# A change to a kernel

A Trainium2 kernel in raw Bass. Each change is traced through the code before it is run; then its result is given, and at the end why.

## The inputs

From the reference program:

~~~python
kernel_name = 'mk_adaln_ffn_d1_seqx_r4_f74301'
_drawn_inputs = setup_inputs
def setup_inputs(seed: int=0):
    np.random.seed(seed)
    _w = jnp.asarray
    def _rec_inputs():
        import jax
        import jax.numpy as jnp
        _rk = jax.random.key(seed)
        x = -1.394e-06 + 0.9999 * jax.random.normal(jax.random.fold_in(_rk, 1), (16, 256, 512), jnp.float32)
        _lenS = 256 - jax.random.randint(jax.random.fold_in(_rk, 7), (16,), 0, max(1, 256 // 4) + 1, jnp.int32)
        _lenS2 = 256 - jax.random.randint(jax.random.fold_in(_rk, 8), (16,), 0, max(1, 256 // 4) + 1, jnp.int32)
        cond_2048 = -0.00499425 + 1.0058 * jax.random.normal(jax.random.fold_in(_rk, 11), (16, 512), jnp.float32)
        return (x, cond_2048)
    x, cond_2048 = _rec_inputs()
    def _L0_cond_setup():
        import jax, jax.numpy as jnp
        import numpy as np
        B, T, D = (16, 128, 512)
        key = jax.random.key(seed)
        k0, k1, k2, k3 = jax.random.split(key, 4)
        scale = 1.0 / np.sqrt(D)
        return {'initial_state': jax.random.normal(k0, (B, D), jnp.float32), 'inputs': jax.random.normal(k1, (B, T, D), jnp.float32), 'W_ih': jax.random.normal(k2, (D, 3 * D), jnp.float32) * scale, 'W_hh': jax.random.normal(k3, (D, 3 * D), jnp.float32) * scale, 'b_ih': jnp.zeros((3 * D,), jnp.float32), 'b_hh': jnp.zeros((3 * D,), jnp.float32)}
    _L0_cond_all = _L0_cond_setup()
    _L0_cond_in = {k: v for k, v in _L0_cond_all.items() if k in ('W_ih', 'W_hh', 'b_ih', 'b_hh')}
    del _L0_cond_all
    def _L0_ffn_setup():
        import jax, jax.numpy as jnp
        import numpy as np
        IN_F, OUT_F = (512, 512)
        N_EXPERTS, RANK, TOP_K = (8, 128, 2)
        key = jax.random.key(seed)
        k_x, k_r, k_a, k_b = jax.random.split(key, 4)
        hidden_states = jax.random.normal(k_x, (4, 1024, IN_F), dtype=jnp.float32)
        router_w = jax.random.normal(k_r, (IN_F, N_EXPERTS), dtype=jnp.float32) * IN_F ** (-0.5)
        Wa = jax.random.normal(k_a, (N_EXPERTS, IN_F, RANK), dtype=jnp.float32) * IN_F ** (-0.5)
        Wb = jax.random.normal(k_b, (N_EXPERTS, RANK, OUT_F), dtype=jnp.float32) * RANK ** (-0.5)
        return {'hidden_states': hidden_states, 'router_w': router_w, 'Wa': Wa, 'Wb': Wb}
    _L0_ffn_all = _L0_ffn_setup()
    _L0_ffn_in = {k: v for k, v in _L0_ffn_all.items() if k in ('router_w', 'Wa', 'Wb')}
    del _L0_ffn_all
    return {'x': x, 'cond_2048': cond_2048, 'L0_cond_W_ih': _L0_cond_in['W_ih'], 'L0_cond_W_hh': _L0_cond_in['W_hh'], 'L0_cond_b_ih': _L0_cond_in['b_ih'], 'L0_cond_b_hh': _L0_cond_in['b_hh'], 'L0_ffn_router_w': _L0_ffn_in['router_w'], 'L0_ffn_Wa': _L0_ffn_in['Wa'], 'L0_ffn_Wb': _L0_ffn_in['Wb']}
def setup_inputs(seed=0):
    import zlib
    import numpy as np
    out = dict(_drawn_inputs(seed))
    spreads = {'L0_cond_b_ih': (0.0, 0.1), 'L0_cond_b_hh': (0.0, 0.1)}
    factors = {}
    for name, (base, spread) in spreads.items():
        noise = np.random.default_rng([zlib.crc32(name.encode()), seed]).standard_normal(out[name].shape)
        drawn = base * np.exp(spread * noise) if base else spread * noise
        out[name] = jnp.asarray(drawn.astype(out[name].dtype))
    for name, factor in factors.items():
        out[name] = (out[name] * factor).astype(out[name].dtype)
    return out
~~~

## The kernel

This version passes the check below. Parts that the changes do not touch are left out, as marked.

~~~python
from contextlib import ExitStack
import concourse.bass as bass
from concourse import mybir
F32 = mybir.dt.float32
F16 = mybir.dt.float16
BF16 = mybir.dt.bfloat16
U32 = mybir.dt.uint32
ALU = mybir.AluOpType
ACT = mybir.ActivationFunctionType
P = 128
PART_SCALE = 128.0
PROD_SCALE = PART_SCALE * PART_SCALE
TERMS = ((0, 0), (0, 1), (1, 0))
NORM_FLOOR = 1e-12
HN, RG, ZG = 0, 1, 2
def wait(eng, sem, value):
    if value > 0:
        eng.wait_ge(sem, value)
def gru_moe_kernel(nc, x, cond, W_ih, W_hh, b_ih, b_hh, router_w, Wa, Wb, out):
    B, T, D = x.shape
    NE, _, R = Wa.shape
    K = D // P
    S = P // B
    NB = T // S
    DOWN, SPLIT, ADD = S + 1, S + 1, S + 6
    YB = 6
    FIRST = 3
# ... lines 28 to 30 left out
    with ExitStack() as ctx:
        def sb(name, shape, dt=F32):
            return ctx.enter_context(nc.sbuf_tensor(name, shape, dt))
        def ps(name, shape):
            return ctx.enter_context(nc.psum_tensor(name, shape, F32))
        def sem(name):
            return ctx.enter_context(nc.semaphore(name))
# ... lines 38 to 40 left out
        hh_place = whh32[:, :, :, :, :].rearrange("p k g j c -> p (k g j c)")
# ... lines 42 to 46 left out
        wx = sb("wx", [P, 2, K, K, 2 * P], F16)
        win = sb("win", [P, 2, K, K, P], F16)
        wa = sb("wa", [P, 2, K, NE, R], F16)
        wb = sb("wb", [P, 2, NE, D], F16)
        rw = sb("rw", [P, 2, K, NE], F16)
        bias_h = sb("bias_h", [P, 3, P])
        bias_i = sb("bias_i", [P, 2, P])
        bias_sums = sb("bias_sums", [P, 2 * P])
        spread_rows = sb("spread_rows", [P, P])
        step_rows = sb("step_rows", [P, 2])
        bias_n = sb("bias_n", [P, K])
        bias_n_scaled = sb("bias_n_scaled", [P, K])
        ones = sb("ones", [P, 1])
        root_pow = sb("root_pow", [P, 1])
# ... lines 61 to 64 left out
        XIN, XS = 5, 3
        cond_sb = sb("cond_sb", [P, P])
        cond_t = sb("cond_t", [P, K, 32])
        xin = sb("xin", [P, XIN, D])
        x128 = sb("x128", [P, D])
        xh = sb("xh", [P, 2, 2, D], F16)
        xs = sb("xs", [P, XS, 2, K, P], F16)
        gi_n = sb("gi_n", [P, 2, K, P])
        HB = 3
        st = sb("st", [P, K, 32], F16)
        hparts = sb("hparts", [P, HB, K, S, 32], F16)
        hist = sb("hist", [P, HB, K, S, B])
        tr = sb("tr", [P, 3 * K, 32])
        pre = sb("pre", [P, 3, K, B])
        rr = sb("rr", [P, K * B])
# ... lines 80 to 106 left out
        gates = [ps(f"gates{i}", [P, 4 * P]) for i in range(2)]
        pairs = [ps(f"pairs{i}", [P, 4 * P]) for i in range(2)]
        nbank = ps("nbank", [P, 4 * P])
        ybank = ps("ybank", [P, 4 * P])
        obanks = [ps(f"obank{i}", [P, 4 * P]) for i in range(2)]
        LAST, LEFT = T - S, T - ADD
        last_o = pairs + obanks + gates[0:1]
        first_banks = [obanks[0], ybank, obanks[0]]
        def n_at(b, m):
            return (gates[1], obanks[1], nbank, obanks[0])[m] if b == 0 else nbank
        def z_at(n):
            return gates[(n + 1) % 2][:, 2 * P:3 * P]
        def y_at(m):
            return nbank[:, 2 * P:3 * P] if m % 2 else ybank[:, 0:P]
        def router_at(f):
            return (ybank if f < NB - 1 else gates[1])[:, P:P + NE + 1]
        def o_at(m):
            return obanks[m % 2] if m < LEFT else last_o[(m - LEFT) % len(last_o)]
# ... lines 125 to 130 left out
        bias_kept = sem("bias_kept")
        bias_put = sem("bias_put")
# ... lines 133 to 138 left out
        weights_split = sem("weights_split")
# ... lines 140 to 143 left out
        cond_turned = sem("cond_turned")
        xhi_ready = sem("xhi_ready")
        x_scaled = sem("x_scaled")
        xlo_begun = sem("xlo_begun")
        xlo_ready = sem("xlo_ready")
        x_turned = [sem(f"x{i}_turned") for i in range(2)]
        pair_done = sem("pair_done")
        primed = sem("primed")
        seeded = sem("seeded")
        gi_done = sem("gi_done")
        gi_ready = sem("gi_ready")
        z_seeded = sem("z_seeded")
        rh_done = sem("rh_done")
# ... lines 157 to 169 left out
        both_parts_ready = sem("both_parts_ready")
# ... lines 171 to 189 left out
        N_CONST = 18
        def upper_half(part):
            return sqs[:, part, :].bitcast(BF16).rearrange("p (c h) -> p c h", h=2)[:, :, 1]
        SQ_STEPS, TOP_STEPS, RN_STEPS, COMB_STEPS = 4, 2, 2, 4
        SPLITS = []
        def split_ih(k):
            for g in range(2):
                src = wih32[:, k, g, :].rearrange("p (j c) -> p j c", j=K)
                parts = [wx[:, p, k, :, g * P:(g + 1) * P] for p in range(2)]
                SPLITS.append((wih_loaded[k], 16, src, parts[0], [(src, parts[0], parts[1])]))
            src = wih32[:, k, 2, :]
            parts = [win[:, p, k, :, :] for p in range(2)]
            src = src.rearrange("p (q m) -> p m q", m=K)
            SPLITS.append((wih_loaded[k], 16, src, parts[0], [(src, parts[0], parts[1])]))
        def split_hh(k):
            for g, col in ((0, RG), (1, ZG), (2, HN)):
                src = whh32[:, k, g, :, :]
                parts = [whh[:, p, k, :, col * P:(col + 1) * P] for p in range(2)]
                SPLITS.append((whh_loaded[k], 16, src, parts[0], [(src, parts[0], parts[1])]))
        for k in range(K):
            split_ih(k)
        N_IH_SPLITS = len(SPLITS)
        for k in range(K):
            split_hh(k)
        N_GRU_SPLITS = len(SPLITS)
        def half_of(half):
            return slice(half * NE // 2, (half + 1) * NE // 2)
        def split_wa(half):
            for k in range(K):
                src = wa32[k][:, half_of(half), :]
                parts = [wa[:, p, k, half_of(half), :] for p in range(2)]
                SPLITS.append((wa_loaded[half][k], 16, src, parts[0], [(src, parts[0], parts[1])]))
        def split_wb(e):
            src = wb32[:, e, :]
            SPLITS.append((wb_loaded[e], 16, src, wb[:, 0, e, :], [(src, wb[:, 0, e, :], wb[:, 1, e, :])]))
        SPLITS.append((rw_loaded, 16, rw32[:, :, :], rw[:, 0, :, :],
                       [(rw32[:, :, :], rw[:, 0, :, :], rw[:, 1, :, :])]))
        N_RW_SPLITS = len(SPLITS)
        wb_split_at, wa_split_at = {}, {}
        for half in range(2):
            split_wa(half)
            wa_split_at[half * NE // 2] = len(SPLITS)
        for e in range(NE):
            split_wb(e)
            wb_split_at[e] = len(SPLITS)
        def splits_before(n):
            return sum(len(SPLITS[i][4]) for i in range(n))
        X_AT = 5
        LEAD = 2
        def past(n):
            return n // S % HB
        block = ctx.enter_context(nc.Block())
        @block.sync
        def _(sp):
            def load_first(b):
                sp.dma_start(xin[:, b % XIN, :], x_blocks[b]).then_inc(first_loaded[b], 16)
            def load_x(b, half):
                wait(sp, acc_done, (b - XIN) * NE + 1)
                sp.dma_start(xin[half * P // 2:(half + 1) * P // 2, b % XIN, :],
                             x_blocks[b, half * S // 2:(half + 1) * S // 2]).then_inc(xin_loaded[b % 2], 16)
            def turn_x(b, part, half):
                ks = slice(half * K // 2, (half + 1) * K // 2)
                sp.dma_start_transpose(xs[:, b % XS, part, ks, :], xh[:, b % 2, part, half * D // 2:(half + 1) * D // 2]
                                       ).then_inc(x_turned[b % 2], 16)
            def store(f, half):
                sp.wait_ge(acc_done, (f + 1) * NE)
                sp.dma_start(out_blocks[f, half * S // 2:(half + 1) * S // 2], outb[half * P // 2:(half + 1) * P // 2, :]
                             ).then_inc(out_sent, 16)
            def load_hh(k):
                sp.dma_start(whh32[:, k, :, :, :].rearrange("p g j c -> p (g j c)"),
                             W_hh.rearrange("(p k) n -> k p n", k=K)[k]).then_inc(whh_loaded[k], 16)
            def load_late(i):
                if i < 2 * K:
                    half, k = i // K, i % K
                    if i == K // 2:
                        sp.wait_ge(weights_split, splits_before(N_GRU_SPLITS))
                    sp.dma_start(wa32[k][:, half_of(half), :], Wa[half_of(half)].rearrange("e (p k) r -> k p e r", k=K)[k]
                                 ).then_inc(wa_loaded[half][k], 16)
                else:
                    e = i - 2 * K
                    sp.dma_start(wb32[:, e, :], Wb[e]).then_inc(wb_loaded[e], 16)
            def beside(n):
                i, s = n // S, n % S
                sp.wait_ge(h_ready, n + 1)
                if LEAD + n < 2 * K + NE:
                    load_late(LEAD + n)
                if n in (1, 2):
                    load_x(FIRST, n - 1)
                if 1 <= i and i + 2 < NB:
                    b = i + 2
                    if s == 0:
                        sp.wait_ge(xhi_ready, b + 1)
                        wait(sp, pair_done, S // 2 * (b - XS + 1))
                        wait(sp, gi_done, K * (b - XS + 1))
                        turn_x(b, 0, 0)
                    if s == 1:
                        turn_x(b, 0, 1)
                    if s == 2:
                        sp.wait_ge(xlo_begun, b + 1 - FIRST)
                        turn_x(b, 1, 0)
                    if s == 5:
                        sp.wait_ge(xlo_ready, b + 1)
                        turn_x(b, 1, 1)
                if 1 <= i and i + 3 < NB and s in (3, 4):
                    load_x(i + 3, s - 3)
                if 2 <= i and s in (6, 7):
                    store(i - 2, s - 6)
            sp.wait_ge(consts_ready, 2)
            groups = "(g j c) -> j g c"
            sp.dma_start(bias_h[0:P:32, HN, :], b_hh[2 * D:3 * D].rearrange("(j c) -> j c", j=K)).then_inc(bias_loaded, 16)
            sp.dma_start(bias_h[0:P:32, RG:ZG + 1, :], b_hh[0:2 * D].rearrange(groups, g=2, j=K)).then_inc(bias_loaded, 16)
            sp.dma_start(bias_i[0:P:32, :, :], b_ih[0:2 * D].rearrange(groups, g=2, j=K)).then_inc(bias_loaded, 16)
            for j in range(K):
# ... lines 303 to 322 left out
        def _(pool):
# ... lines 324 to 346 left out
            def split_x(b, half, n):
                of = slice(half * D // 2, (half + 1) * D // 2)
                pool.wait_ge(xhi_ready, b + 1)
                pool.wait_ge(x_scaled, b - 2)
                pool.wait_ge(both_parts_ready, 2 * (n + 2))
                low = nc.gpsimd.tensor_tensor(xh[:, b % 2, 1, of], x128[:, of], xh[:, b % 2, 0, of], ALU.subtract)
                low.then_inc(xlo_ready if half else xlo_begun, 1)
            def fold_squares(f, n):
                pool.wait_ge(sq_ready, f + 1)
                if n < T:
                    pool.wait_ge(both_parts_ready, 2 * (n + 2))
                nc.gpsimd.tensor_tensor(sq2[:, :], sq[:, 0:2 * P], sq[:, 2 * P:4 * P], ALU.add).then_inc(sq_step, 1)
            def add_squares(f, n):
                pool.wait_ge(sq_step, f * SQ_STEPS + 1)
                wait(pool, logits_done, f)
                if n < T:
                    pool.wait_ge(both_parts_ready, 2 * (n + 2))
                nc.gpsimd.tensor_tensor(sqs[:, 0, :], sq2[:, 0:P], sq2[:, P:2 * P], ALU.add).then_inc(sq_step, 1)
            def less_upper_half(f, part):
                pool.wait_ge(sq_step, f * SQ_STEPS + 2 + part)
                nc.gpsimd.tensor_tensor(sqs[:, part + 1, :], sqs[:, part, :], upper_half(part), ALU.subtract
                                        ).then_inc(sq_step, 1)
            def low_y(m):
                pool.wait_ge(yhi_ready, m + 1)
                pool.wait_ge(y32_ready, m + 1)
                wait(pool, o_done, m - YB + 1)
                nc.gpsimd.tensor_tensor(y[:, m % YB, 1, :], y32[:, :], y[:, m % YB, 0, :], ALU.subtract
                                        ).then_inc(ylo_ready, 1)
            def invert_norm(f):
                r0, most = f * RN_STEPS, NORM_FLOOR * PROD_SCALE
                pool.wait_ge(router_read, f + 1)
                nc.gpsimd.tensor_scalar(normf[:, :], router[:, NE:NE + 1], PROD_SCALE, most * most, ALU.mult, ALU.max
                                        ).then_inc(rnorm_step, 1)
                pool.wait_ge(rnorm_step, r0 + 1)
                wait(pool, wt_ready, f)
                nc.gpsimd.tensor_tensor(rnorm[:, :], normf[:, :], root_pow[:, :], ALU.pow).then_inc(rnorm_step, 1)
            def gaps(f):
                pool.wait_ge(top_step, f * TOP_STEPS + 1)
                wait(pool, wt_ready, f)
                nc.gpsimd.tensor_tensor(gap[:, 0:1], top[:, 0:1], top[:, 1:2], ALU.subtract).then_inc(gap_ready, 1)
                nc.gpsimd.tensor_tensor(gap[:, 1:2], top[:, 1:2], top[:, 0:1], ALU.subtract).then_inc(gap_ready, 1)
                pool.wait_ge(top_step, (f + 1) * TOP_STEPS)
                nc.gpsimd.tensor_copy(top_no[:, :], top_at[:, :]).then_inc(gap_ready, 1)
            def combine(f):
                c0 = f * COMB_STEPS
                pool.wait_ge(wt_ready, f + 1)
                nc.gpsimd.tensor_scalar(wts[:, :], wt[:, :], 1 / PROD_SCALE, None, ALU.mult).then_inc(comb_step, 1)
                pool.wait_ge(comb_step, c0 + 1)
                pool.wait_ge(gap_ready, 3 * (f + 1))
                for t in range(2):
                    nc.gpsimd.tensor_scalar(pick[:, t, :], expert_no[:, :], top_no[:, t:t + 1], wts[:, t:t + 1],
                                            ALU.is_equal, ALU.mult).then_inc(comb_step, 1)
                pool.wait_ge(comb_step, c0 + 3)
                wait(pool, acc_done, f * NE)
                nc.gpsimd.tensor_tensor(comb[:, :], pick[:, 0, :], pick[:, 1, :], ALU.add).then_inc(comb_step, 1)
            def prepare_state():
                pool.wait_ge(cond_turned, 1)
                nc.gpsimd.tensor_scalar(hist[:, past(-1), :, S - 1, :], cond_t[:, :, 0:B], PART_SCALE, None, ALU.mult
                                        ).then_inc(h_ready, 1)
                pool.wait_ge(h_ready, 1)
                pool.wait_ge(primed, 2)
                nc.gpsimd.tensor_copy(st[:, :, 0:B], hist[:, past(-1), :, S - 1, :]).then_inc(hhi_ready, 1)
                pool.wait_ge(bias_n_loaded, 16)
                nc.gpsimd.tensor_scalar(bias_n_scaled[:, :], bias_n[:, :], PROD_SCALE, None, ALU.mult
                                        ).then_inc(bias_n_ready, 1)
            prepare_state()
            def beside(n):
                i, s = n // S, n % S
                if s == 1 and 1 <= i:
                    fold_squares(i - 1, n)
                if s == 2 and 1 <= i:
                    add_squares(i - 1, n)
                    less_upper_half(i - 1, 0)
                if s == 3 and 1 <= i:
                    less_upper_half(i - 1, 1)
                if s in (0, 4) and 1 <= i and i + 2 < NB:
                    split_x(i + 2, s // 4, n)
                if 0 <= n - SPLIT:
                    low_y(n - SPLIT)
                if s == 3 and 1 <= i:
                    invert_norm(i - 1)
                    gaps(i - 1)
                if s == 4 and 1 <= i:
                    combine(i - 1)
# ... lines 431 to 447 left out
        def _(act):
# ... lines 449 to 453 left out
            def split_weights(n):
                loaded, count, src, hi, _ = SPLITS[n]
                act.wait_ge(loaded, count)
                nc.scalar.activation(hi, src, ACT.Copy, scale=PART_SCALE).then_inc(hi_split, 1)
            def split_first(b):
                act.wait_ge(first_turned, b + 1)
                nc.scalar.activation(xs[:, b, 0, :, :].rearrange("p k t -> p (k t)"), first_banks[b][:, :], ACT.Copy,
                                     scale=PART_SCALE).then_inc(xhi_ready, 1)
            def split_x(b):
                act.wait_ge(xin_loaded[b % 2], 32 * ((b - FIRST) // 2 + 1))
                wait(act, x_turned[b % 2], 64 * ((b - FIRST) // 2))
                nc.scalar.activation(xh[:, b % 2, 0, :], xin[:, b % XIN, :], ACT.Copy, scale=PART_SCALE
                                     ).then_inc(xhi_ready, 1)
            def scale_x(b):
                wait(act, xlo_ready, b)
                nc.scalar.activation(x128[:, :], xin[:, b % XIN, :], ACT.Copy, scale=PART_SCALE).then_inc(x_scaled, 1)
            def seed(n):
                q = n % 2
                act.wait_ge(pair_done, n // 2 + 1)
                wait(act, rh_turned, n - 1)
                wait(act, z_turned, n - 2)
                if n == 1:
                    act.wait_ge(gi_ready, 1)
                    act.wait_ge(z_turned, 1)
                nc.scalar.activation(gates[n % 2][:, 0:2 * P], pairs[n // 2 % 2][:, 0:2 * P], ACT.Copy,
                                     scale=step_rows[:, q:q + 1]).then_inc(seeded, 1)
            def seed_z(n):
                q = n % 2
                act.wait_ge(pair_done, n // 2 + 1)
                wait(act, rh_turned, n)
                wait(act, z_turned, n - 1)
                if n == 0:
                    act.wait_ge(gi_ready, 1)
                nc.scalar.activation(z_at(n), pairs[n // 2 % 2][:, 2 * P:3 * P], ACT.Copy,
                                     scale=step_rows[:, q:q + 1]).then_inc(z_seeded, 1)
            def keep_biases():
                act.wait_ge(bias_done, 1)
                nc.scalar.activation(bias_sums[:, :], pairs[1][:, P:3 * P], ACT.Copy).then_inc(bias_kept, 1)
            def put_biases(p):
                act.wait_ge(z_seeded, 2 * (p - 1))
                nc.scalar.activation(pairs[p % 2][:, P:3 * P], bias_sums[:, :], ACT.Copy).then_inc(bias_put, 1)
            def add_gi_bias(b, m):
                act.wait_ge(gi_done, K * b + m + 1)
                if b >= 2:
                    act.wait_ge(y_done, (b - 2) * NE + 2 * m + 2)
                nc.scalar.activation(gi_n[:, b % 2, m, :], n_at(b, m)[:, 0:P], ACT.Identity,
                                     bias=bias_n_scaled[:, m:m + 1]).then_inc(gi_ready, 1)
            def copy_high(n):
                act.wait_ge(hhi_ready, n + 2)
                nc.scalar.activation(hparts[:, past(n), :, n % S, 0:B], st[:, :, 0:B], ACT.Copy
                                     ).then_inc(both_parts_ready, 1)
            def gru_step(n):
                act.wait_ge(rh_summed, n + 1)
                nc.scalar.activation(rr[:, :], pre[:, RG, :, :].rearrange("p k b -> p (k b)"), ACT.Sigmoid,
                                     scale=1 / PROD_SCALE).then_inc(r_ready, 1)
                act.wait_ge(z_summed, n + 1)
                zpre = pre[:, ZG, :, :].rearrange("p k b -> p (k b)")
                nc.scalar.activation(zz[:, :, :].rearrange("p k b -> p (k b)"), zpre, ACT.Sigmoid,
                                     scale=1 / PROD_SCALE).then_inc(z_ready, 1)
                nc.scalar.activation(omz[:, :], zpre, ACT.Sigmoid, scale=-1 / PROD_SCALE)
                act.wait_ge(npre_ready, n + 1)
# ... lines 515 to 520 left out
            def square(f):
                wait(act, sq_step, (f - 1) * SQ_STEPS + 1)
                act.wait_ge(h_ready, (f + 1) * S + 1)
                nc.scalar.activation(sq[:, :], hist[:, f % HB, :, :, :].rearrange("p k s b -> p (k s b)"), ACT.Square
                                     ).then_inc(sq_ready, 1)
            def gather_states(f, part):
                act.wait_ge(both_parts_ready, 2 * ((f + 1) * S + 1))
                wait(act, logits_done, f)
                nc.scalar.activation(hf[:, part, :, :].rearrange("p k (s b) -> p (k s) b", b=B),
                                     hparts[:, f % HB, :, :, part * B:(part + 1) * B].rearrange(
                                         "p k s b -> p (k s) b"), ACT.Copy).then_inc(hf_ready, 1)
            def read_router(f):
                act.wait_ge(logits_done, f + 1)
                wait(act, top_step, f * TOP_STEPS)
                wait(act, rnorm_step, f * RN_STEPS)
                nc.scalar.activation(router[:, :], router_at(f), ACT.Copy).then_inc(router_read, 1)
            def weigh(f):
                act.wait_ge(rnorm_step, (f + 1) * RN_STEPS)
                act.wait_ge(gap_ready, 3 * f + 2)
                wait(act, comb_step, f * COMB_STEPS)
                nc.scalar.activation(wt[:, :], gap[:, :], ACT.Sigmoid, scale=rnorm[:, :]).then_inc(wt_ready, 1)
            def split_y(m):
                act.wait_ge(y_done, m + 1)
                wait(act, o_done, m - YB + 1)
                nc.scalar.activation(y[:, m % YB, 0, :], y_at(m), ACT.Copy, scale=1 / PART_SCALE
                                     ).then_inc(yhi_ready, 1)
                wait(act, ylo_ready, m)
                nc.scalar.activation(y32[:, :], y_at(m), ACT.Copy, scale=1 / PART_SCALE).then_inc(y32_ready, 1)
            def beside(n):
                i, s = n // S, n % S
                if n + 2 < T:
                    seed(n + 2)
                if s == 3 and 1 <= i:
                    read_router(i - 1)
                if 0 <= n - SPLIT:
                    split_y(n - SPLIT)
                if s % 2 == 0 and n + 4 < T:
                    put_biases(n // 2 + 2)
                if s % 2 and i + 1 < NB:
                    add_gi_bias(i + 1, s // 2)
                if s == 0 and 1 <= i:
                    square(i - 1)
                if s in (1, 2) and 1 <= i:
                    gather_states(i - 1, s - 1)
                if s == 4 and 1 <= i:
                    weigh(i - 1)
                if s == X_AT and i + 3 < NB:
                    split_x(i + 3)
                if s == X_AT + 2 and i + 3 < NB:
                    scale_x(i + 3)
                if n == 0:
                    split_first(2)
                if 0 <= n < len(SPLITS) - N_GRU_SPLITS:
                    split_weights(N_GRU_SPLITS + n)
# ... lines 575 to 613 left out
            def split_first(b):
                hi, lo = [xs[:, b, part, :, :].rearrange("p k t -> p (k t)") for part in range(2)]
                dve.wait_ge(xhi_ready, b + 1)
                nc.vector.scalar_tensor_tensor(out=lo, in0=first_banks[b][:, :], scalar=PART_SCALE, in1=hi,
                                               op0=ALU.mult, op1=ALU.subtract).then_inc(xlo_ready, 1)
            def split_weights(n):
                dve.wait_ge(hi_split, n + 1)
                for src, hi, lo in SPLITS[n][4]:
                    nc.vector.scalar_tensor_tensor(out=lo, in0=src, scalar=PART_SCALE, in1=hi, op0=ALU.mult,
                                                   op1=ALU.subtract).then_inc(weights_split, 1)
            def high_low(n):
                dve.wait_ge(h_ready, n + 2)
                nc.vector.tensor_tensor(hparts[:, past(n), :, n % S, B:2 * B], hist[:, past(n), :, n % S, :],
                                        st[:, :, 0:B], ALU.subtract).then_inc(both_parts_ready, 1)
            def turn_state():
                dve.wait_ge(cond_loaded, 16 * K)
                nc.vector.transpose(cond_t[:, :, :], cond_sb[:, :].rearrange("p (c k) -> p k c", k=K)
                                    ).then_inc(cond_turned, 1)
            def low_state():
                dve.wait_ge(hhi_ready, 1)
                high_low(-1)
# ... lines 635 to 666 left out
            def rank_experts(f):
                dve.wait_ge(router_read, f + 1)
                wait(dve, gap_ready, 3 * f)
                nc.vector.max(top[:, :], router[:, 0:NE]).then_inc(top_step, 1)
                dve.wait_ge(top_step, f * TOP_STEPS + 1)
                nc.vector.max_index(top_at[:, :], top[:, :], router[:, 0:NE]).then_inc(top_step, 1)
# ... lines 673 to 691 left out
            def beside(n):
                i, s = n // S, n % S
                if 0 <= n - ADD < T:
                    add_expert(n - ADD)
                if s == 3 and 1 <= i <= NB:
                    rank_experts(i - 1)
                if n < FIRST - 1:
                    split_first(n + 1)
                if 0 <= n - 1 < len(SPLITS) - N_GRU_SPLITS:
                    split_weights(N_GRU_SPLITS + n - 1)
            def last_experts():
                for m in range(LEFT, T):
                    add_expert(m)
                    if m == LEFT + 3:
                        rank_experts(NB - 1)
# ... lines 707 to 719 left out
        def _(pe):
            def turned(b, k, part):
                return xs[:, b % XS, part, k, :]
            def turn_first(b):
                pe.wait_ge(first_loaded[b], 16)
                if b == 2:
                    pe.wait_ge(gi_ready, K)
                for k in range(K):
                    mm = nc.tensor.transpose(first_banks[b][:, k * P:(k + 1) * P], xin[:, b, k * P:(k + 1) * P],
                                             ident[:, :])
                mm.then_inc(first_turned, 1)
            def wait_turned(b):
                if b < FIRST:
                    pe.wait_ge(xlo_ready, b + 1)
                else:
                    pe.wait_ge(x_turned[b % 2], 64 * ((b - FIRST) // 2 + 1))
            def pair_part(p, ks):
                bank, b, t0 = pairs[p % 2], 2 * p // S, 2 * p % S * B
                if 0 in ks:
                    if p == 1:
                        pe.wait_ge(bias_kept, 1)
                    wait(pe, bias_put, p - 1)
                    wait_turned(b)
                for k in ks:
                    for ph, pw in TERMS:
                        for j in range(K):
                            mm = nc.tensor.matmul(bank[32 * j:32 * j + 32, P:3 * P], turned(b, k, ph)[:, t0:t0 + 2 * B],
                                                  wx[:, pw, k, j, :], start=False, stop=(k == K - 1),
                                                  skip_group_check=True)
                if K - 1 in ks:
                    mm.then_inc(pair_done, 1)
            def put_first_biases():
                pe.wait_ge(bias_loaded, 16 * 3)
                for bank in pairs:
                    nc.tensor.matmul(bank[:, 0:3 * P], spread_rows[:, :],
                                     bias_h[:, :, :].rearrange("p g c -> p (g c)"), start=True, stop=False,
                                     skip_group_check=True)
                    mm = nc.tensor.matmul(bank[:, P:3 * P], spread_rows[:, :],
                                          bias_i[:, :, :].rearrange("p g c -> p (g c)"), start=False, stop=True,
                                          skip_group_check=True)
                mm.then_inc(bias_done, 1)
            def n_part(b, m, n):
                wait_turned(b)
                pe.wait_ge(gi_ready, K * b + m)
                wait(pe, yhi_ready, n - SPLIT)
                wait(pe, y32_ready, n - SPLIT)
                for k in range(K):
                    for ph, pw in TERMS:
                        mm = nc.tensor.matmul(n_at(b, m)[:, 0:P], win[:, pw, k, m, :], turned(b, k, ph),
                                              start=(k == 0 and (ph, pw) == TERMS[0]),
                                              stop=(k == K - 1 and (ph, pw) == TERMS[-1]), skip_group_check=True)
                mm.then_inc(gi_done, 1)
            def first_parts(k):
                pe.wait_ge(weights_split, splits_before(3 * (k + 1)))
                for m in range(K):
                    for ph, pw in TERMS:
                        mm = nc.tensor.matmul(n_at(0, m)[:, 0:P], win[:, pw, k, m, :], turned(0, k, ph),
                                              start=(m >= 1 and k == 0 and (ph, pw) == TERMS[0]), stop=(k == K - 1),
                                              skip_group_check=True)
                    if k == K - 1:
                        mm.then_inc(gi_done, 1)
                pair_part(0, (k,))
            def first_state_part():
# ... lines 783 to 827 left out
            def route(f):
                if f == 0:
                    pe.wait_ge(weights_split, splits_before(N_RW_SPLITS))
                if f == NB - 1:
                    pe.wait_ge(rh_turned, T)
                    pe.wait_ge(z_turned, T)
                wait(pe, router_read, f)
                pe.wait_ge(sq_step, (f + 1) * SQ_STEPS)
                for part in range(3):
                    nc.tensor.matmul(router_at(f)[:, NE:NE + 1], upper_half(part), ones_bf[:, :],
                                     start=(part == 0), stop=(part == 2), skip_group_check=True)
                pe.wait_ge(hf_ready, 2 * (f + 1))
                n = 0
                for k in range(K):
                    for ph, pw in TERMS:
                        mm = nc.tensor.matmul(router_at(f)[:, 0:NE], hf[:, ph, k, :], rw[:, pw, k, :], start=(n == 0),
                                              stop=(n == 3 * K - 1), skip_group_check=True)
                        n += 1
                mm.then_inc(logits_done, 1)
            def expert_down(m):
                f, e = m // NE, m % NE
                wait(pe, yhi_ready, m - 1)
                wait(pe, y32_ready, m - 1)
                if m % 2 == 0 and e >= NE // 2 and m < LAST:
                    pe.wait_ge(router_read, f + 1)
                if m % 2:
                    pe.wait_ge(gi_ready, min(K * (f + 2) + m % NE // 2, K * NB))
                if e == 0:
                    pe.wait_ge(both_parts_ready, 2 * ((f + 1) * S + 1))
                if m in wa_split_at:
                    pe.wait_ge(weights_split, splits_before(wa_split_at[m]))
                n = 0
                for k in range(K):
                    for ph, pw in TERMS:
                        mm = nc.tensor.matmul(y_at(m), wa[:, pw, k, e, :],
                                              hparts[:, f % HB, k, :, ph * B:(ph + 1) * B],
                                              start=(n == 0), stop=(n == 3 * K - 1), skip_group_check=True)
                        n += 1
                mm.then_inc(y_done, 1)
            def up_term(m, term, tiles):
                ph, pw = TERMS[term]
                rows = P // tiles
                for j in range(tiles):
                    mm = nc.tensor.matmul(o_at(m)[rows * j:rows * j + rows, :], y[:, m % YB, ph, rows * j:rows * j + rows],
                                          wb[:, pw, m % NE, :], start=(term == 0), stop=(term == 2),
                                          skip_group_check=True)
                if term == 2:
                    mm.then_inc(o_done, 1)
            def up_ready(m):
                pe.wait_ge(ylo_ready, m + 1)
                wait(pe, acc_done, m - 1)
                if m in wb_split_at:
                    pe.wait_ge(weights_split, splits_before(wb_split_at[m]))
            def last_up(m):
                pe.wait_ge(ylo_ready, m + 1)
                if o_at(m) in obanks and m < LEFT + len(last_o):
                    pe.wait_ge(acc_done, LEFT)
                elif o_at(m) in pairs and m < LEFT + len(last_o):
                    pe.wait_ge(seeded, T)
                    pe.wait_ge(z_seeded, T)
                elif o_at(m) in gates and m < LEFT + len(last_o):
                    pe.wait_ge(rh_turned, T)
                    pe.wait_ge(z_turned, T)
                else:
                    pe.wait_ge(acc_done, m - len(last_o) + 1)
                for term in range(3):
                    up_term(m, term, 1)
            def beside_odd(n):
                i, s = n // S, n % S
                if 0 <= n - ADD:
                    up_term(n - ADD, 2, 1)
                if 0 <= n - DOWN:
                    expert_down(n - DOWN)
                if i + 1 < NB:
                    n_part(i + 1, s // 2, n)
                if s == 3 and 1 <= i:
                    route(i - 1)
                if 0 <= n - DOWN:
                    expert_down(n - DOWN + 1)
            def beside_even(n):
                if n == 0:
                    pair_part(1, (2, 3))
                    turn_first(2)
                elif n + 2 < T:
                    pair_part(n // 2 + 1, range(K))
                if 0 <= n - ADD:
                    up_ready(n - ADD)
                    for term in range(3):
                        up_term(n - ADD, term, K)
                    up_ready(n - ADD + 1)
                    for term in range(2):
                        up_term(n - ADD + 1, term, K)
            def last_experts():
                last_up(LEFT)
                last_up(LEFT + 1)
                for m in range(LAST, T):
                    expert_down(m)
                    last_up(m + LEFT + 2 - LAST)
                    if m == LAST + 1:
                        route(NB - 1)
                for m in range(T + LEFT + 2 - LAST, T):
                    last_up(m)
# ... lines 930 to 953 left out
_INS = ['x', 'cond_2048', 'L0_cond_W_ih', 'L0_cond_W_hh', 'L0_cond_b_ih', 'L0_cond_b_hh', 'L0_ffn_router_w',
        'L0_ffn_Wa', 'L0_ffn_Wb']
def kernel(**inputs):
# ... lines 957 to 961 left out
    for name in _INS:
        a = np.ascontiguousarray(inputs[name])
        arrays[f"in_{name}"] = a
        args.append(nc.dram_tensor(f"in_{name}", a.shape, mybir.dt.from_np(a.dtype), kind="ExternalInput").ap())
    shape = inputs['x'].shape
    args.append(nc.dram_tensor("out_0", shape, F32, kind="ExternalOutput").ap())
# ... lines 968 to 970 left out
~~~

## The check

Each version is built for the chip and then run in the instruction-level simulator with its race detector on. The run must end, and the outputs must be finite and agree with the reference within bounds. A version can fail by a data race, a semaphore race, a deadlock, NaN or inf, wrong values, a read of memory that it has not written, or a refusal by the build. The simulator fills memory that was never written with NaN and refuses most reads of bytes that still belong to an earlier tile.

## Change 1, to the kernel above

~~~diff
--- before.py
+++ after.py
@@ -51,7 +51,7 @@
         rw = sb("rw", [P, 2, K, NE], F16)
         bias_h = sb("bias_h", [P, 3, P])
         bias_i = sb("bias_i", [P, 2, P])
-        bias_sums = sb("bias_sums", [P, 2 * P])
+        bias_sums = sb("bias_sums", [P, 3 * P])
         spread_rows = sb("spread_rows", [P, P])
         step_rows = sb("step_rows", [P, 2])
         bias_n = sb("bias_n", [P, K])
@@ -70,6 +70,11 @@
         xh = sb("xh", [P, 2, 2, D], F16)
         xs = sb("xs", [P, XS, 2, K, P], F16)
         gi_n = sb("gi_n", [P, 2, K, P])
+        GS, GZ = 4, 4
+        at_gs = 2 * NE * R
+        at_gz = at_gs + GS * D
+        gate_rows = hh_place[:, at_gs:at_gz].rearrange("p (i n) -> p i n", i=GS)
+        gate_in = hh_place[:, at_gz:at_gz + GZ * 3 * P].rearrange("p (i n) -> p i n", i=GZ)
         HB = 3
         st = sb("st", [P, K, 32], F16)
         hparts = sb("hparts", [P, HB, K, S, 32], F16)
@@ -114,6 +119,8 @@
         first_banks = [obanks[0], ybank, obanks[0]]
         def n_at(b, m):
             return (gates[1], obanks[1], nbank, obanks[0])[m] if b == 0 else nbank
+        def gates_at(b, half):
+            return (obanks[1], ybank)[half] if b == 1 else pairs[half]
         def z_at(n):
             return gates[(n + 1) % 2][:, 2 * P:3 * P]
         def y_at(m):
@@ -147,6 +154,11 @@
         xlo_begun = sem("xlo_begun")
         xlo_ready = sem("xlo_ready")
         x_turned = [sem(f"x{i}_turned") for i in range(2)]
+        x_rest_turned = [sem(f"x{i}_rest_turned") for i in range(2)]
+        gates_done = sem("gates_done")
+        gates_copied = sem("gates_copied")
+        gates_biased = sem("gates_biased")
+        gates_moved = [sem(f"gates{i}_moved") for i in range(2)]
         pair_done = sem("pair_done")
         primed = sem("primed")
         seeded = sem("seeded")
@@ -250,7 +262,17 @@
             def turn_x(b, part, half):
                 ks = slice(half * K // 2, (half + 1) * K // 2)
                 sp.dma_start_transpose(xs[:, b % XS, part, ks, :], xh[:, b % 2, part, half * D // 2:(half + 1) * D // 2]
-                                       ).then_inc(x_turned[b % 2], 16)
+                                       ).then_inc((x_rest_turned if part and half else x_turned)[b % 2], 16)
+            def move_gates(n):
+                b, t0 = n // S, n % S * B
+                sp.wait_ge(gates_copied, 2 * b)
+                sp.wait_ge(gates_biased, min(GZ, n - S + 1))
+                sp.wait_ge(seeded, n - GZ + 1)
+                sp.wait_ge(z_seeded, n - GZ + 1)
+                for j in range(K):
+                    sp.dma_start(gate_in[32 * j:32 * j + B, n % GZ, P:3 * P],
+                                 gate_rows[t0:t0 + B, (2 * (b - 1) + j // 2) % GS, j % 2 * 2 * P:(j % 2 + 1) * 2 * P]
+                                 ).then_inc(gates_moved[n % 2], 16)
             def store(f, half):
                 sp.wait_ge(acc_done, (f + 1) * NE)
                 sp.dma_start(out_blocks[f, half * S // 2:(half + 1) * S // 2], outb[half * P // 2:(half + 1) * P // 2, :]
@@ -275,11 +297,14 @@
                     load_late(LEAD + n)
                 if n in (1, 2):
                     load_x(FIRST, n - 1)
+                if S <= n + 3 < T:
+                    move_gates(n + 3)
                 if 1 <= i and i + 2 < NB:
                     b = i + 2
                     if s == 0:
                         sp.wait_ge(xhi_ready, b + 1)
-                        wait(sp, pair_done, S // 2 * (b - XS + 1))
+                        sp.wait_ge(pair_done, S // 2)
+                        wait(sp, gates_done, 2 * (b - XS))
                         wait(sp, gi_done, K * (b - XS + 1))
                         turn_x(b, 0, 0)
                     if s == 1:
@@ -409,9 +434,17 @@
                 pool.wait_ge(bias_n_loaded, 16)
                 nc.gpsimd.tensor_scalar(bias_n_scaled[:, :], bias_n[:, :], PROD_SCALE, None, ALU.mult
                                         ).then_inc(bias_n_ready, 1)
+            def bias_gates(i, n):
+                pool.wait_ge(bias_kept, 1)
+                pool.wait_ge(weights_split, splits_before(N_GRU_SPLITS))
+                pool.wait_ge(both_parts_ready, 2 * (n + 2))
+                nc.gpsimd.tensor_scalar(gate_in[:, i, :], bias_sums[:, :], step_rows[:, 1:2], None, ALU.mult
+                                        ).then_inc(gates_biased, 1)
             prepare_state()
             def beside(n):
                 i, s = n // S, n % S
+                if n < GZ:
+                    bias_gates(n, n)
                 if s == 1 and 1 <= i:
                     fold_squares(i - 1, n)
                 if s == 2 and 1 <= i:
@@ -461,37 +494,58 @@
                                      scale=PART_SCALE).then_inc(xhi_ready, 1)
             def split_x(b):
                 act.wait_ge(xin_loaded[b % 2], 32 * ((b - FIRST) // 2 + 1))
-                wait(act, x_turned[b % 2], 64 * ((b - FIRST) // 2))
+                wait(act, x_turned[b % 2], 48 * ((b - FIRST) // 2))
+                wait(act, x_rest_turned[b % 2], 16 * ((b - FIRST) // 2))
                 nc.scalar.activation(xh[:, b % 2, 0, :], xin[:, b % XIN, :], ACT.Copy, scale=PART_SCALE
                                      ).then_inc(xhi_ready, 1)
             def scale_x(b):
                 wait(act, xlo_ready, b)
                 nc.scalar.activation(x128[:, :], xin[:, b % XIN, :], ACT.Copy, scale=PART_SCALE).then_inc(x_scaled, 1)
             def seed(n):
-                q = n % 2
-                act.wait_ge(pair_done, n // 2 + 1)
+                if n < S:
+                    act.wait_ge(pair_done, n // 2 + 1)
+                else:
+                    act.wait_ge(gates_moved[n % 2], 64 * ((n - S) // 2 + 1))
                 wait(act, rh_turned, n - 1)
                 wait(act, z_turned, n - 2)
                 if n == 1:
                     act.wait_ge(gi_ready, 1)
                     act.wait_ge(z_turned, 1)
-                nc.scalar.activation(gates[n % 2][:, 0:2 * P], pairs[n // 2 % 2][:, 0:2 * P], ACT.Copy,
-                                     scale=step_rows[:, q:q + 1]).then_inc(seeded, 1)
+                if n < S:
+                    nc.scalar.activation(gates[n % 2][:, 0:2 * P], pairs[n // 2 % 2][:, 0:2 * P], ACT.Copy,
+                                         scale=step_rows[:, n % 2:n % 2 + 1]).then_inc(seeded, 1)
+                else:
+                    nc.scalar.activation(gates[n % 2][:, 0:2 * P], gate_in[:, n % GZ, 0:2 * P], ACT.Copy
+                                         ).then_inc(seeded, 1)
             def seed_z(n):
-                q = n % 2
-                act.wait_ge(pair_done, n // 2 + 1)
+                if n < S:
+                    act.wait_ge(pair_done, n // 2 + 1)
+                else:
+                    act.wait_ge(gates_moved[n % 2], 64 * ((n - S) // 2 + 1))
                 wait(act, rh_turned, n)
                 wait(act, z_turned, n - 1)
                 if n == 0:
                     act.wait_ge(gi_ready, 1)
-                nc.scalar.activation(z_at(n), pairs[n // 2 % 2][:, 2 * P:3 * P], ACT.Copy,
-                                     scale=step_rows[:, q:q + 1]).then_inc(z_seeded, 1)
+                if n < S:
+                    nc.scalar.activation(z_at(n), pairs[n // 2 % 2][:, 2 * P:3 * P], ACT.Copy,
+                                         scale=step_rows[:, n % 2:n % 2 + 1]).then_inc(z_seeded, 1)
+                else:
+                    nc.scalar.activation(z_at(n), gate_in[:, n % GZ, 2 * P:3 * P], ACT.Copy).then_inc(z_seeded, 1)
+            def copy_gates(b, half):
+                i = 2 * (b - 1) + half
+                act.wait_ge(gates_done, i + 1)
+                if i == 0:
+                    act.wait_ge(weights_split, splits_before(N_GRU_SPLITS))
+                if i >= GS:
+                    for q in range(2):
+                        act.wait_ge(gates_moved[q], 64 * S // 2 * (b - GS // 2))
+                nc.scalar.activation(gate_rows[:, i % GS, :], gates_at(b, half)[:, :], ACT.Copy).then_inc(gates_copied, 1)
             def keep_biases():
                 act.wait_ge(bias_done, 1)
-                nc.scalar.activation(bias_sums[:, :], pairs[1][:, P:3 * P], ACT.Copy).then_inc(bias_kept, 1)
+                nc.scalar.activation(bias_sums[:, :], pairs[1][:, 0:3 * P], ACT.Copy).then_inc(bias_kept, 1)
             def put_biases(p):
                 act.wait_ge(z_seeded, 2 * (p - 1))
-                nc.scalar.activation(pairs[p % 2][:, P:3 * P], bias_sums[:, :], ACT.Copy).then_inc(bias_put, 1)
+                nc.scalar.activation(pairs[p % 2][:, P:3 * P], bias_sums[:, P:3 * P], ACT.Copy).then_inc(bias_put, 1)
             def add_gi_bias(b, m):
                 act.wait_ge(gi_done, K * b + m + 1)
                 if b >= 2:
@@ -554,8 +608,10 @@
                     read_router(i - 1)
                 if 0 <= n - SPLIT:
                     split_y(n - SPLIT)
-                if s % 2 == 0 and n + 4 < T:
+                if n in (0, 2):
                     put_biases(n // 2 + 2)
+                if s in (3, 4) and i + 1 < NB:
+                    copy_gates(i + 1, s - 3)
                 if s % 2 and i + 1 < NB:
                     add_gi_bias(i + 1, s // 2)
                 if s == 0 and 1 <= i:
@@ -732,7 +788,10 @@
                 if b < FIRST:
                     pe.wait_ge(xlo_ready, b + 1)
                 else:
-                    pe.wait_ge(x_turned[b % 2], 64 * ((b - FIRST) // 2 + 1))
+                    pe.wait_ge(x_turned[b % 2], 48 * ((b - FIRST) // 2 + 1))
+            def wait_rest_turned(b):
+                if b >= FIRST:
+                    pe.wait_ge(x_rest_turned[b % 2], 16 * ((b - FIRST) // 2 + 1))
             def pair_part(p, ks):
                 bank, b, t0 = pairs[p % 2], 2 * p // S, 2 * p % S * B
                 if 0 in ks:
@@ -748,6 +807,28 @@
                                                   skip_group_check=True)
                 if K - 1 in ks:
                     mm.then_inc(pair_done, 1)
+            def gate_part(b, half, ks, tiles):
+                rows = P // tiles
+                wait_turned(b)
+                if K - 1 in ks:
+                    wait_rest_turned(b)
+                if b == 1:
+                    pe.wait_ge(gi_ready, 2)
+                elif b == 2:
+                    pe.wait_ge(seeded, S // 2 + 2 * half + 2)
+                    pe.wait_ge(z_seeded, S // 2 + 2 * half + 2)
+                else:
+                    pe.wait_ge(gates_copied, 2 * (b - 2) + half + 1)
+                for k in ks:
+                    for ph, pw in TERMS:
+                        for j in range(tiles):
+                            mm = nc.tensor.matmul(gates_at(b, half)[rows * j:rows * j + rows, :],
+                                                  turned(b, k, ph)[:, rows * j:rows * j + rows],
+                                                  wx[:, pw, k, 2 * half:2 * half + 2, :].rearrange("p j c -> p (j c)"),
+                                                  start=(k == 0 and (ph, pw) == TERMS[0]),
+                                                  stop=(k == K - 1 and (ph, pw) == TERMS[-1]), skip_group_check=True)
+                if K - 1 in ks:
+                    mm.then_inc(gates_done, 1)
             def put_first_biases():
                 pe.wait_ge(bias_loaded, 16 * 3)
                 for bank in pairs:
@@ -760,6 +841,7 @@
                 mm.then_inc(bias_done, 1)
             def n_part(b, m, n):
                 wait_turned(b)
+                wait_rest_turned(b)
                 pe.wait_ge(gi_ready, K * b + m)
                 wait(pe, yhi_ready, n - SPLIT)
                 wait(pe, y32_ready, n - SPLIT)
@@ -848,6 +930,8 @@
                 f, e = m // NE, m % NE
                 wait(pe, yhi_ready, m - 1)
                 wait(pe, y32_ready, m - 1)
+                if m == 0:
+                    pe.wait_ge(gates_copied, 2)
                 if m % 2 == 0 and e >= NE // 2 and m < LAST:
                     pe.wait_ge(router_read, f + 1)
                 if m % 2:
@@ -876,6 +960,8 @@
             def up_ready(m):
                 pe.wait_ge(ylo_ready, m + 1)
                 wait(pe, acc_done, m - 1)
+                if m == 1:
+                    pe.wait_ge(gates_copied, 1)
                 if m in wb_split_at:
                     pe.wait_ge(weights_split, splits_before(wb_split_at[m]))
             def last_up(m):
@@ -883,8 +969,7 @@
                 if o_at(m) in obanks and m < LEFT + len(last_o):
                     pe.wait_ge(acc_done, LEFT)
                 elif o_at(m) in pairs and m < LEFT + len(last_o):
-                    pe.wait_ge(seeded, T)
-                    pe.wait_ge(z_seeded, T)
+                    pe.wait_ge(gates_copied, 2 * (NB - 1))
                 elif o_at(m) in gates and m < LEFT + len(last_o):
                     pe.wait_ge(rh_turned, T)
                     pe.wait_ge(z_turned, T)
@@ -900,16 +985,23 @@
                     expert_down(n - DOWN)
                 if i + 1 < NB:
                     n_part(i + 1, s // 2, n)
+                if n in (1, 3):
+                    gate_part(1, n // 2, (0, 1), 1)
                 if s == 3 and 1 <= i:
                     route(i - 1)
                 if 0 <= n - DOWN:
                     expert_down(n - DOWN + 1)
             def beside_even(n):
+                i, s = n // S, n % S
                 if n == 0:
                     pair_part(1, (2, 3))
                     turn_first(2)
-                elif n + 2 < T:
+                elif n + 2 < S:
                     pair_part(n // 2 + 1, range(K))
+                    gate_part(1, n // 4, (2, 3), K)
+                b, part = (i + 2, 0) if s == 6 else (i + 1, s // 2 + 1)
+                if n >= 6 and b < NB:
+                    gate_part(b, part // 2, (2, 3) if part % 2 else (0, 1), K)
                 if 0 <= n - ADD:
                     up_ready(n - ADD)
                     for term in range(3):
~~~

### Trace

1. Hunks in order.
- `bias_sums` grows to 3P.
- `gate_rows` (4 slots of 512) and `gate_in` (4 slots of 384) are laid over `hh_place`.
- `gates_at` picks `obanks[1]`/`ybank` for block 1 and `pairs` afterwards.
- Eight semaphores are added.
- SP: the last quarter of `turn_x` moves to `x_rest_turned`; `move_gates` is new; the reuse wait on xs changes.
- Pool: `bias_gates`.
- ACT: `seed` and `seed_z` read `gate_in` from n = 8; `copy_gates` is new; `put_biases` runs only at n = 0 and 2.
- PE: `gate_part`, `wait_rest_turned`, new waits in `expert_down`, `up_ready` and `last_up`, and a new schedule in `beside_even` and `beside_odd`.

2. Constants: B=16, T=256, K=4, S=8, NB=32, NE=8, ADD=14. `hh_place` has 4·3·4·128 = 6144 floats. `at_gs`=2048, `at_gz`=4096, end 5632, so it fits. The placement of `wa32` is left out. `load_late` takes the HH split wait from k=2 on, which fits two k slices of 1024 in the first 2048, though the layout itself is unseen. The first writers of the new area, `copy_gates(1,0)` and `bias_gates`, both wait for `splits_before(N_GRU_SPLITS)`. SBUF growth is 512 bytes per partition.

3. Is the bias lost when the DMA overwrites `P:3 * P`? The move writes rows 32j to 32j+15 only. `bias_gates` scales by `step_rows[:, 1:2]`, the odd-step mask, which keeps rows 32j+16 to 32j+31. The old odd-step seed likewise left the other half zero, so both halves must be summed later. Products in the lower half and bias in the upper give the same sum. The HN columns 0:P keep their bias. `keep_biases` reads 0:3P, all written by `put_first_biases`. The numbers hold.

4. Indices of the move: `gate_part` writes row t·16+b and columns for j = 2·half and 2·half+1, 256 each. The move takes slot `(2*(b-1)+j//2)%4` and columns `j%2*256`. For n=8, t0=0; for n=15, t0=112. Correct. The destination has partition in dim 0 and 256 contiguous floats.

5. PE schedule. Block 1: half 0 at n=1 and 2, half 1 at n=3 and 4. Block 2: n=6, 8, 10, 12. In general block b has its parts at s=6 of block b-2, then s=0, 2, 4 of block b-1. ACT copies at s=3 and s=4 of block b-1, after `gates_done` 2(b-1)-1 and 2(b-1). The last block, 31, is finished at n=244. Every k is covered once. The stationary slices are 32 columns or all 128, and each output is one bank. `start` clears each quadrant once, at k=0, even when tiles=1 is followed by tiles=4.

6. Bank reuse. `obanks[1]`: `gi_ready` ≥ 2 follows `add_gi_bias(0,1)`. `ybank`: `xlo_ready` ≥ 2 follows both reads by `split_first(1)`. Afterwards `expert_down(0)` waits for two copies, and `up_ready(1)` for one. `pairs[0]` for block 2 waits for `seeded` 6, the last seed from pair 2; `pairs[1]` waits for 8. Block 3 half 0 waits for `gates_copied` 3, which is block 2 half 0. `last_up` waits for 62, all the copies. Ordered.

7. xs reuse: `turn_x(3)` needs `pair_done` 4; `turn_x(4)` needs `gates_done` 2, block 1; `gi_done` stays. The first three transposes add 48. The separate quarter is the low part of k=2,3, used only by parts with K-1 and by `n_part`, and both call `wait_rest_turned`. These close.

8. Deadlock? `seed(16)` in ACT `beside(14)` needs `move_gates(16)` from SP `beside(13)`, which needs `gates_copied` 4 from ACT `beside(12)`, itself fed by PE `beside_even(12)`. All point backwards. The store in SP `beside(8i+6)` comes after that step's move and needs experts through 8i-9, added in DVE `beside(8i+5)`. No cycle appears.

9. Data slots. `move_gates(n)` waits for `seeded` and `z_seeded` n-3, so seed n-4 has read slot n%4. `copy_gates(b)` waits for 256(b-2) on each parity, all moves of block b-2; for b=3 that is 256. `gates_biased` is 1 for n=8 and 4 from n=11. No data race is left here.

10. Does the count on `gates_moved[n % 2]` identify its move? Each move adds 4·16 = 64. `seed(m)` waits for 64·((m-8)//2+1). Moves m and m+2 share a semaphore. For m=10: `move_gates(10)` is issued in SP `beside(7)` and `move_gates(12)` in SP `beside(9)`. The latter's waits are `h_ready` ≥ 10, `gates_copied` ≥ 2, `gates_biased` ≥ 4, `seeded` ≥ 9 and `z_seeded` ≥ 9. `h_ready` is 1 after the initial state, so 10 means step 8 has finished. `seeded` 9 means `seed(8)`. `seed(10)` and `seed_z(10)` wait for move 10. The new `copy_gates` waits do not help, since they concern blocks two back.

11. Could step 8 imply `seed(10)`? `seed(10)` is in ACT `beside(8)`. `put_biases` in `beside(n)` waits for `z_seeded` n+2, so `seed_z(n+1)` precedes it. The printed `gru_step` is contiguous as far as its wait for `npre_ready`. The ACT main loop and the tail of `gru_step` are left out. If `beside(8)` follows `gru_step(8)`, `h_ready` 10 can arrive before `seed(10)` has passed its wait. If it precedes it, the tie exists. Because `beside` opens with a seed needing `rh_turned` of the same step and then carries long copies, the first order is the likelier.

12. Under that order moves 10 and 12 can be in flight together on `gates_moved[0]`. The Trainium skill's DMA page says that completion is not FIFO per issuing engine and that two DMAs in flight on one semaphore can satisfy a wait before the earlier one has landed. The wait for 128 can then be met by part of move 12. Four data slots and a lead of three steps stand against only two semaphores. A middle trip, m=100, gives the same: `move_gates(102)` requires `seeded` 99, not 101.

13. Forecast: arithmetic, layouts, banks and slots trace clean. The exposed place is the shared completion count in step 10. No printed line orders the consumer of move 10 before the issue of move 12, so a semaphore race is the leading outcome. A pass remains open through the unseen position of ACT's `beside`.

Verdict before the run: it fails with a semaphore race (chance of passing: 47 in 100).

### Result

The version failed with a semaphore race.

~~~text
SemaphoreRace: SP (I-112) increments semaphore 154:gates0_moved from 64 to 80 and is not ordered after Activation (I-5376)'s wait for it >= 64, which can be met by SP (I-92) (incremented it to 16), SP (I-93) (incremented it to 32), SP (I-94) (incremented it to 48), SP (I-95) (incremented it to 64) and also by SP (I-93) (incremented it to 32), SP (I-94) (incremented it to 48), SP (I-95) (incremented it to 64) and this update: on hardware the wait may pass after either.
~~~

## Trying a fix

Steps 10 to 12 found this. I-92 to I-95 are likely move 8's four DMAs, I-112 the first of move 10, I-5376 the wait of `seed(8)` for 64. `move_gates(10)` asks only `seeded` 7; it has to ask 9, so `move_gates(n)` needs `seeded` ≥ n-1.

~~~diff
--- before.py
+++ after.py
@@ -268,5 +268,5 @@
                 sp.wait_ge(gates_copied, 2 * b)
                 sp.wait_ge(gates_biased, min(GZ, n - S + 1))
-                sp.wait_ge(seeded, n - GZ + 1)
+                sp.wait_ge(seeded, n - 1)
                 sp.wait_ge(z_seeded, n - GZ + 1)
                 for j in range(K):
~~~

Move n now follows `seed(n-2)`, which waited for all of move n-2. The later waits of `seed_z(n-2)` and `copy_gates` count increments that already precede the new ones, so they are safe too. Slots keep their `z_seeded` wait. `seed(n-2)` opens ACT `beside(n-4)`, while SP `beside(n-3)` already needs step n-4, so no cycle appears. No semaphore or space is added. A fault in left-out lines remains the risk. Chance of passing: 87 in 100.

The patched version passed the check.

The pass confirms that `seeded` ≥ n-1 removes the reported race; the patched version was not run on a chip. The patch cures the fault: from move 10 on, each move follows a seed that waited for move n-2. It gives up having moves n-2 and n in flight together. "it has to ask 9" is too strong: one semaphore per slot of `gate_in`, with matching counts, would mend it too. The printed diff settles more than "likely" says: only `move_gates` increments `gates_moved`, so I-92 to I-95 are move 8 and I-112 is the first of move 10. Whether I-5376 belongs to `seed(8)` or to `seed_z(8)`, which waits for the same count, rests on the left-out ACT loop.

## Why change 1 failed

The rule comes from the message. The Trainium skill's DMA page supports it: with two DMAs in flight on one semaphore, the later one's increments can fill the count before the earlier one has landed. An increment is safe if ordered after the wait, or after the increments that the wait counted. Before the change the seeds read `pairs` behind `pair_done`, raised by matmuls, which complete in program order. A chip could seed the gates from rows not yet landed; not run.

The trace in hindsight. The forecast was right. Steps 10 and 12 decided it: move m+2 shares the semaphore but waits only for `seeded` m-1. The trace worked it at moves 10 and 12; the message reports it one pair earlier.

Step 1 miscounts: "Eight semaphores are added". The diff adds seven: two `x_rest_turned`, `gates_done`, `gates_copied`, `gates_biased` and two `gates_moved`.

Step 5 is false: "after `gates_done` 2(b-1)-1 and 2(b-1)". `copy_gates` waits for i+1 with i = 2(b-1)+half, so 2b-1 and 2b, which is 1 and 2 for b=1.

Step 11 uses the wait of `put_biases` in `beside(n)` around step 8, but the change keeps that call only at n = 0 and 2, as step 1 says. The place of `beside` in the left-out ACT loop was a guess; the result settles that nothing ordered the reported increment behind the wait. Step 3's reading of `step_rows` as a mask also rested on left-out lines, and the pass of the patched version supports its values.

To carry over. When DMAs into a ring of slots count completions on fewer semaphores than slots, check for each wait that every increment it does not count is ordered after that wait or after the increments that it counts, for instance through a consumer that waited for them. DMAs that one wait counts together, like the four of one move, may be in flight together. A guard on slot reuse can give this order when each slot has its own semaphore; with fewer semaphores than slots it may come too late, as here.
